# Re-spacing of the per-position schedule (projection, PV, max, head-transpose and stats slots) across the engines of the AdaLN attention and channel-mix kernel

A Trainium2 kernel in raw Bass, reviewed for correctness before it was run.

## The reference

~~~python
import numpy as np
import jax
import jax.numpy as jnp
def _softmax(x, axis=-1):
    return jax.nn.softmax(x, axis=axis)
def _gelu(x):
    return jax.nn.gelu(x, approximate=True)
def _silu(x):
    return jax.nn.silu(x)
def _sigmoid(x):
    return jax.nn.sigmoid(x)
def _layernorm(x, axis=-1, eps=1e-05):
    m = jnp.mean(x, axis=axis, keepdims=True)
    v = jnp.var(x, axis=axis, keepdims=True)
    return (x - m) / jnp.sqrt(v + eps)
def _scatter_add(tgt, idx, src, axis=0):
    return tgt.at[idx].add(src)
def _segment_sum(src, seg, n):
    return jax.ops.segment_sum(src, seg, n)
kernel_name = 'mk_adaln_d1_jaxref_r4_6e475c'
def setup_inputs(seed: int=0):
    np.random.seed(seed)
    _w = jnp.asarray
    def _L0_attn_setup():
        import jax, jax.numpy as jnp
        import numpy as np
        import math
        B, T, E, H = (4, 512, 256, 16)
        D = E // H
        rng = jax.random.key(seed)
        k1, k2, k3, k4, k5 = jax.random.split(rng, 5)
        scale_w = 1.0 / math.sqrt(E)
        return {'query': jax.random.normal(k1, (B, T, E), jnp.float32), 'key': jax.random.normal(k2, (B, T, E), jnp.float32), 'value': jax.random.normal(k3, (B, T, E), jnp.float32), 'in_proj_weight': jax.random.normal(k4, (3 * E, E), jnp.float32) * scale_w, 'out_proj_weight': jax.random.normal(k5, (E, E), jnp.float32) * scale_w}
    _L0_attn_in = _L0_attn_setup()
    def _L0_ffn_setup():
        import jax, jax.numpy as jnp
        import numpy as np
        DIM = 256
        def _reference_tuple_inner(x, W_r, W_k, W_v, mu_r, mu_k):
            B, T, C = x.shape
            x_prev = jnp.concatenate([jnp.zeros((B, 1, C), x.dtype), x[:, :-1, :]], axis=1)
            xr = mu_r * x + (1.0 - mu_r) * x_prev
            xk = mu_k * x + (1.0 - mu_k) * x_prev
            r = jax.nn.sigmoid(jnp.einsum('btc,dc->btd', xr, W_r))
            k = jnp.einsum('btc,dc->btd', xk, W_k)
            k_act = jnp.square(jax.nn.relu(k))
            out = r * jnp.einsum('btc,dc->btd', k_act, W_v)
            new_state = x[:, -1, :]
            return (out, new_state)
        key = jax.random.key(seed)
        ks = jax.random.split(key, 6)
        B, T, C = (8, 512, DIM)
        x = jax.random.normal(ks[0], (B, T, C), dtype=jnp.float32)
        s = 1.0 / np.sqrt(C)
        W_r = jax.random.uniform(ks[1], (C, C), jnp.float32, -s, s)
        W_k = jax.random.uniform(ks[2], (C, C), jnp.float32, -s, s)
        W_v = jax.random.uniform(ks[3], (C, C), jnp.float32, -s, s)
        mu_r = jax.random.uniform(ks[4], (C,), jnp.float32)
        mu_k = jax.random.uniform(ks[5], (C,), jnp.float32)
        return {'x': x, 'W_r': W_r, 'W_k': W_k, 'W_v': W_v, 'mu_r': mu_r, 'mu_k': mu_k}
    _L0_ffn_in = _L0_ffn_setup()
    _L0_c = _w((lambda *s: np.random.randn(*s).astype(np.float32) * 0.05)(16, 256))
    _L0_wmod = _w((lambda *s: np.random.randn(*s).astype(np.float32) * 0.05)(256, 6 * 256) * 256 ** (-0.5))
    _d = {'L0_attn_query': _L0_attn_in['query'], 'L0_attn_key': _L0_attn_in['key'], 'L0_attn_value': _L0_attn_in['value'], 'L0_attn_in_proj_weight': _L0_attn_in['in_proj_weight'], 'L0_attn_out_proj_weight': _L0_attn_in['out_proj_weight'], 'L0_ffn_W_r': _L0_ffn_in['W_r'], 'L0_ffn_W_k': _L0_ffn_in['W_k'], 'L0_ffn_W_v': _L0_ffn_in['W_v'], 'L0_ffn_mu_r': _L0_ffn_in['mu_r'], 'L0_ffn_mu_k': _L0_ffn_in['mu_k'], 'L0_c': _L0_c, 'L0_wmod': _L0_wmod}
    _x0 = _d['L0_attn_query']
    _d['L0_attn_query'] = jax.random.normal(jax.random.fold_in(jax.random.key(seed), 1), (16, 512, 256), dtype=_x0.dtype)
    del _x0
    return _d
def reference(L0_attn_query, L0_attn_key, L0_attn_value, L0_attn_in_proj_weight, L0_attn_out_proj_weight, L0_ffn_W_r, L0_ffn_W_k, L0_ffn_W_v, L0_ffn_mu_r, L0_ffn_mu_k, L0_c, L0_wmod):
    def _L0_attn_ref(query, key, value, in_proj_weight, out_proj_weight):
        import jax, jax.numpy as jnp
        import numpy as np
        import math
        B, T, E, H = (4, 512, 256, 16)
        D = E // H
        b, t, e = query.shape
        qkv = jnp.einsum('bte,fe->btf', query, in_proj_weight).reshape(b, t, 3, H, D)
        q = jnp.transpose(qkv[:, :, 0], (0, 2, 1, 3))
        k = jnp.transpose(qkv[:, :, 1], (0, 2, 1, 3))
        v = jnp.transpose(qkv[:, :, 2], (0, 2, 1, 3))
        q = q / math.sqrt(D)
        scores = jnp.einsum('bhqd,bhkd->bhqk', q, k)
        pos = jnp.arange(t)
        causal = pos[:, None] >= pos[None, :]
        scores = jnp.where(causal[None, None], scores, jnp.float32(-jnp.inf))
        attn = jax.nn.softmax(scores, axis=-1)
        out = jnp.einsum('bhqk,bhkd->bhqd', attn, v)
        out = jnp.transpose(out, (0, 2, 1, 3)).reshape(b, t, e)
        out = jnp.einsum('bte,fe->btf', out, out_proj_weight)
        return out
    def _L0_ffn_ref(x, W_r, W_k, W_v, mu_r, mu_k):
        import jax, jax.numpy as jnp
        import numpy as np
        DIM = 256
        def _reference_tuple_inner(x, W_r, W_k, W_v, mu_r, mu_k):
            B, T, C = x.shape
            x_prev = jnp.concatenate([jnp.zeros((B, 1, C), x.dtype), x[:, :-1, :]], axis=1)
            xr = mu_r * x + (1.0 - mu_r) * x_prev
            xk = mu_k * x + (1.0 - mu_k) * x_prev
            r = jax.nn.sigmoid(jnp.einsum('btc,dc->btd', xr, W_r))
            k = jnp.einsum('btc,dc->btd', xk, W_k)
            k_act = jnp.square(jax.nn.relu(k))
            out = r * jnp.einsum('btc,dc->btd', k_act, W_v)
            new_state = x[:, -1, :]
            return (out, new_state)
        return _reference_tuple_inner(x, W_r, W_k, W_v, mu_r, mu_k)[0]
    x = L0_attn_query
    mod = (_silu(L0_c) @ L0_wmod).reshape(L0_c.shape[0], 6, 1, -1)
    sa, ca, ga, sb, cb, gb = (mod[:, 0], mod[:, 1], mod[:, 2], mod[:, 3], mod[:, 4], mod[:, 5])
    ga = (2 * (ga >= 0) - 1) * jnp.maximum(jnp.abs(ga), 0.25)
    gb = (2 * (gb >= 0) - 1) * jnp.maximum(jnp.abs(gb), 0.25)
    h = _layernorm(x, axis=-1) * (1 + ca) + sa
    x = x + ga * _L0_attn_ref(h, L0_attn_key, L0_attn_value, L0_attn_in_proj_weight, L0_attn_out_proj_weight)
    h = _layernorm(x, axis=-1) * (1 + cb) + sb
    x = x + gb * _L0_ffn_ref(h, L0_ffn_W_r, L0_ffn_W_k, L0_ffn_W_v, L0_ffn_mu_r, L0_ffn_mu_k)
    return x
_drawn_inputs = setup_inputs
def setup_inputs(seed=0):
    import zlib
    import numpy as np
    out = dict(_drawn_inputs(seed))
    spreads = {}
    factors = {'L0_ffn_W_r': 8.0,
     'L0_ffn_W_k': 3.019,
     'L0_ffn_W_v': 2.766,
     'L0_ffn_mu_r': 8.0,
     'L0_ffn_mu_k': 5.004}
    for name, (base, spread) in spreads.items():
        noise = np.random.default_rng([zlib.crc32(name.encode()), seed]).standard_normal(out[name].shape)
        drawn = base * np.exp(spread * noise) if base else spread * noise
        out[name] = jnp.asarray(drawn.astype(out[name].dtype))
    for name, factor in factors.items():
        out[name] = (out[name] * factor).astype(out[name].dtype)
    return out
~~~

## The kernel before

This version passed the check below.

Parts that the change does not touch are left out, as marked.

~~~python
import concourse.bass as bass
from concourse import mybir
from contextlib import ExitStack
def adaln_attention_channel_mix_kernel(nc, x, qk_w, v_w, o_w, r_w, k_w, c_w, mu_r, mu_k, cond, mod_w, out):
    f32, bf16, i32 = mybir.dt.float32, mybir.dt.bfloat16, mybir.dt.int32
    ALU, ACT, AX = mybir.AluOpType, mybir.ActivationFunctionType, mybir.AxisListType
    B, T, E = x.shape
    P = 128
    TT = T // P
    EC = E // P
    H, D = 16, 16
    HS = P // D
    SL = H // HS
    HG = 4
    GS = HS // HG
    CT = 32
    NPC = 3
    KQ = 6 * D
    KS = KQ + 2
    RING = 4
    HT = sum(T - kb * P for kb in range(TT))
    SCALE = 1.0 / D ** 0.5
    EPS = 1e-5
    RSQRT_SEED = float(0x5f3759df)
    NEWTON = 3
    STATS_STEPS = 4 + 3 * NEWTON
    NEG = -1e30
    UM = 11
    UE = 10
    KBO = [0, T, 2 * T, T + 384]
    QR, KR = [(0, 3, 0), (3, 2, 0), (5, 1, 0)], [(0, 0), (1, 0), (2, 0), (3, 1), (4, 1), (5, 2)]
    NPOS = GS * UM
    PV_BEFORE, PV_THIS = 2, 14
    MAX_ENDS, MAXT_AT = 15, 16
    STATS1_AT, NORM1_AT, XNT_AT = 1, 2, (4, 5)
    QK_AT = (6, 2)
    HEADT_AT, ATTNT_AT, OUT_AT, NORM2_AT = (3, 5, 7, 9), (11, 13), (15, 17), 19
    XN2T_AT, DIFF_AT, MIX_AT, KEY_AT, REC_AT, VAL_AT = (1, 3), 4, (6, 7), (9, 11), (13, 15), (18, 20)
    def max_units(k):
        return range(min(NPOS, NPOS * k // MAX_ENDS), min(NPOS, NPOS * (k + 1) // MAX_ENDS))
    gate_dram = nc.dram_tensor("gate_rows", [B, 2 * E], f32, kind="Internal").ap()
    modc_dram = nc.dram_tensor("mod_columns", [B, P, 8], f32, kind="Internal").ap()
    q_dram = nc.dram_tensor("q_pieces", [RING, NPC, P, T], bf16, kind="Internal").ap()
    k_dram = nc.dram_tensor("k_pieces", [RING, NPC, P, T], bf16, kind="Internal").ap()
    m_dram = nc.dram_tensor("max_pieces", [RING, 2, HS, T], bf16, kind="Internal").ap()
    ctx = ExitStack()
    with ctx:
        def sb(name, shape, dt=f32):
            return ctx.enter_context(nc.sbuf_tensor(name, shape, dt))
        def sem(name):
            return ctx.enter_context(nc.semaphore(name))
        qk_sb = sb("qk_sb", [P, EC, 2 * E])
        v_sb = sb("v_sb", [P, EC, E])
        o_sb = sb("o_sb", [P, EC, E])
        r_sb = sb("r_sb", [P, EC, E])
        k_sb = sb("k_sb", [P, EC, E])
        c_sb = sb("c_sb", [P, EC, E])
        og_sb = sb("og_sb", [P, EC, E])
        cg_sb = sb("cg_sb", [P, EC, E])
        mu_sb = sb("mu_sb", [P, 2, EC])
        gate_sb = sb("gate_sb", [P, 2 * E])
        mpre = sb("mpre", [P, 8])
        mpost = sb("mpost", [P, 8])
        ident = sb("ident", [P, P])
        identb = sb("identb", [P, P], bf16)
        nidentb = sb("nidentb", [P, P], bf16)
        maskb = sb("maskb", [P, P], bf16)
        xin = sb("xin", [P, TT, E])
        st1 = sb("st1", [P, TT, 6])
        mv1 = sb("mv1", [P, TT, 2])
        nwt = sb("nwt", [P, 4, TT])
        rs1 = sb("rs1", [P, TT])
        nm1 = sb("nm1", [P, TT])
        hT = sb("hT", [P, EC, T])
        qsp = sb("qsp", [P, NPC, T], bf16)
        ksp = sb("ksp", [P, NPC, T], bf16)
        Qs = [sb(f"Qs{r}", [KS, HS, T], bf16) for r in range(RING)]
        Ks = [sb(f"Ks{r}", [KS, HS, T], bf16) for r in range(RING)]
        Va = [sb(f"Va{r}", [P, TT, HS, CT]) for r in range(RING)]
        rmax = sb("rmax", [P, TT, HS])
        mT = sb("mT", [HS, 2, T], bf16)
        PT = [sb(f"PT{g}", [P, HG, HT]) for g in range(GS)]
        oT = sb("oT", [P, SL * GS, T])
        pool_mark = sb("pool_mark", [P, 1])
        rec = sb("rec", [P, H])
        attn = sb("attn", [P, TT, E])
        aT = sb("aT", [P, EC, T])
        x1 = sb("x1", [P, TT, E])
        st2 = sb("st2", [P, TT, 6])
        mv2 = sb("mv2", [P, TT, 2])
        rs2 = sb("rs2", [P, TT])
        nm2 = sb("nm2", [P, TT])
        h2 = sb("h2", [P, EC, T + 1])
        xr = sb("xr", [P, EC, T])
        xk = sb("xk", [P, EC, T])
        ka = sb("ka", [P, EC, T])
        y = sb("y", [P, TT, E])
        mod_sb = sb_view(PT[0], P, EC, 6 * E)
        cond_sb = y[:, 0, 0:EC * B].rearrange("p (c b) -> p c b", c=EC)
        th_sb = y[:, 1, 0:EC * B].rearrange("p (c b) -> p c b", c=EC)
        sT = y[:, 2, 0:EC * B].rearrange("p (c b) -> p c b", c=EC)
        gr = [xr[0:B, 0, :], xr[0:B, 1, :], xk[0:B, 0, :], xk[0:B, 1, :]]
        modc = ka[:, 0, 0:B * 8].rearrange("p (b k) -> p b k", k=8)
        def bank(name):
            return ctx.enter_context(nc.psum_tensor(name, [P, 512], f32))
        ES = [bank(f"scores{i}") for i in range(2)]
        MX = [bank(f"maxed{i}") for i in range(2)]
        OT = [bank(f"pv{i}") for i in range(2)]
        PA = bank("pre_bank")
        PB = bank("post_bank")
# ... lines 111 to 194 left out
        def _(sp):
# ... lines 196 to 249 left out
            def half(b, par, i, first, last):
# ... lines 251 to 258 left out
                if i == 0:
                    max_rows(n + 1, ring(par, 1))
                elif not last:
                    max_rows(n + 1, ring(1 - par, 0))
            def epilogue():
# ... lines 264 to 267 left out
        def _(pe):
# ... lines 269 to 288 left out
            def xn_transpose(b, c):
# ... lines 290 to 297 left out
                last.then_inc(xnT_full, 1)
            def project_piece(b, i, which, j):
                n = SL * b + i
                full, piece, sp_tile = (q_full, q_piece, qsp) if which == 0 else (k_full, k_piece, ksp)
                if j == 0:
                    if which == 1:
                        pe.wait_ge(q_piece, NPC * (n + 1))
                    elif i == 0:
                        pe.wait_ge(hT_done, EC * (b + 1))
                    else:
# ... lines 308 to 314 left out
                else:
                    pe.wait_ge(piece, NPC * n + j)
                    last = mm(PA[:, :], nidentb[:, :], sp_tile[:, j - 1, :], start=False, stop=True,
                              skip_group_check=True)
# ... lines 319 to 369 left out
                last.then_inc(pv_full, 1)
            def head_transpose(b, t):
                if t == 0:
                    pe.wait_ge(oT_done, SL * GS * (b + 1))
                    if later(2 * b):
                        pe.wait_ge(y_done, 2 * b)
                else:
                    pe.wait_ge(attn_done, TT * b + t)
                for g in range(SL * GS):
                    last = nc.tensor.transpose(PB[:, g * P:(g + 1) * P], oT[:, g, t * P:(t + 1) * P], ident[:, :])
                last.then_inc(oTT_full, 1)
            def attn_transpose(b, c):
                if c == 0:
                    pe.wait_ge(attn_done, TT * (b + 1))
                else:
                    pe.wait_ge(aT_done, EC * b + c)
                for t in range(TT):
                    last = nc.tensor.transpose(PB[:, t * P:(t + 1) * P], attn[:, t, c * P:(c + 1) * P], ident[:, :])
                last.then_inc(aT_full, 1)
            def token_product(actT, w, j):
                for t in (2 * j, 2 * j + 1):
                    for c in range(EC):
                        last = mm(PB[:, (t % 2) * E:(t % 2 + 1) * E], actT[:, c, t * P:(t + 1) * P], w[:, c, :],
                                  start=(c == 0), stop=(c == EC - 1))
                return last
            def out_project(b, j):
                if j == 0:
                    pe.wait_ge(aT_done, EC * (b + 1))
                    pe.wait_ge(gates_folded, 2 * b + 1)
                else:
                    pe.wait_ge(x1_done, 2 * b + j)
                token_product(aT, og_sb, j).then_inc(o_full, 1)
            def xn2_transpose(b, c):
                if c == 0:
                    pe.wait_ge(xn2_ready, b + 1)
                else:
                    pe.wait_ge(h2_done, EC * b + c)
                for t in range(TT):
                    last = nc.tensor.transpose(PB[:, t * P:(t + 1) * P], attn[:, t, c * P:(c + 1) * P], ident[:, :])
                last.then_inc(xn2T_full, 1)
            def key_project(b, co):
                if co == 0:
                    pe.wait_ge(mixed, 2 * b + 1)
                else:
                    pe.wait_ge(relu_done, EC * b + co)
                for c in range(EC):
                    last = mm(PB[:, :], k_sb[:, c, co * P:(co + 1) * P], xk[:, c, :],
                              start=(c == 0), stop=(c == EC - 1))
                last.then_inc(kp_full, 1)
            def receptance_project(b, j):
                if j == 0:
                    pe.wait_ge(mixed, 2 * b + 2)
                    pe.wait_ge(relu_done, EC * (b + 1))
                else:
                    pe.wait_ge(tanh_done, 2 * b + j)
                token_product(xr, r_sb, j).then_inc(rp_full, 1)
            def value_project(b, j):
                if j == 0:
                    pe.wait_ge(tanh_done, 2 * (b + 1))
                    pe.wait_ge(act_done, EC * (b + 1))
                    pe.wait_ge(gates_folded, 2 * b + 2)
                else:
                    pe.wait_ge(y_done, 2 * b + j)
                token_product(ka, cg_sb, j).then_inc(vp_full, 1)
            def pre_step(b, i, k):
                k0 = QK_AT[i]
                if i == 0 and k in XNT_AT:
                    xn_transpose(b, XNT_AT.index(k))
                if k0 <= k < k0 + 3:
                    project_piece(b, i, 0, k - k0)
                elif k0 + 3 <= k < k0 + 6:
                    project_piece(b, i, 1, k - k0 - 3)
                elif k == k0 + 6:
                    project_v(SL * b + i, i)
            def post_step(b, i, k):
                if i == 0:
                    if k in HEADT_AT:
                        head_transpose(b, HEADT_AT.index(k))
                    elif k in ATTNT_AT:
                        attn_transpose(b, ATTNT_AT.index(k))
                    elif k in OUT_AT:
                        out_project(b, OUT_AT.index(k))
                else:
                    if k in XN2T_AT:
                        xn2_transpose(b, XN2T_AT.index(k))
                    elif k in KEY_AT:
                        key_project(b, KEY_AT.index(k))
                    elif k in REC_AT:
                        receptance_project(b, REC_AT.index(k))
                    elif k in VAL_AT:
                        value_project(b, VAL_AT.index(k))
            def prologue():
                for i in range(SL):
                    for k in range(NPOS):
                        pre_step(0, i, k)
                for u in range(GS * UM):
                    max_unit(0, 0, u)
                max_transpose(0)
            def half(b, par, i, first, last):
                n = SL * b + i
                r, rn = ring(par, i), ring(par, 1) if i == 0 else ring(1 - par, 0)
                for k in range(NPOS):
                    g, u = divmod(k, UM)
                    if i == 0 or not last:
                        for m in max_units(k):
                            max_unit(n + 1, rn, m)
                    if u < UE:
                        score_unit(n, r, UE * g + u)
                    if k == PV_BEFORE and not (first and i == 0):
                        pv(n - 1, (r - 1) % RING, 1)
                    if k == PV_THIS:
                        pv(n, r, 0)
                    if not last:
                        pre_step(b + 1, i, k)
                    if k == MAXT_AT and (i == 0 or not last):
                        max_transpose(n + 1)
                    if not first:
                        post_step(b - 1, i, k)
            def epilogue():
                pv(SL * B - 1, RING - 1, 1)
                for i in range(SL):
                    for k in range(NPOS):
                        post_step(B - 1, i, k)
            slots(pe, prologue, half, epilogue)
        @block.scalar
        def _(act):
            fn = nc.scalar.activation
            act.wait_ge(cond_loaded, 32)
            fn(th_sb, cond_sb, ACT.Tanh, scale=0.5).then_inc(th_ready, 1)
            def norm1(b):
                act.wait_ge(rstd1_ready, b + 1)
                for t in range(TT):
                    last = fn(xin[:, t, :], xin[:, t, :], ACT.Identity, bias=nm1[:, t:t + 1], scale=rs1[:, t:t + 1])
                last.then_inc(xn1_ready, 1)
            def modulate1(b, c):
                act.wait_ge(xnT_full, EC * b + c + 1)
                act.wait_ge(mpre_loaded, 16 * (b + 1))
                if c == 0:
                    if later(SL * b):
                        act.wait_ge(v_full, SL * b)
                fn(hT[:, c, :], PA[:, :], ACT.Identity, bias=mpre[:, c:c + 1], scale=mpre[:, EC + c:EC + c + 1])\
                    .then_inc(hT_done, 1)
            def piece(n, which, j):
                full, done, tile, stored = ((q_full, q_piece, qsp, q_stored) if which == 0 else
                                            (k_full, k_piece, ksp, k_stored))
                act.wait_ge(full, NPC * n + j + 1)
                if j == 0:
                    if later(16 * n):
                        act.wait_ge(stored, 16 * n)
                fn(tile[:, j, :], PA[:, :], ACT.Copy).then_inc(done, 1)
            def max_piece(n):
                act.wait_ge(mT_full, n + 1)
                if later(16 * n):
                    act.wait_ge(m_stored, 16 * n)
                fn(mT[:, 0, :], PA[0:HS, :], ACT.Copy, scale=-1.0).then_inc(m1_ready, 1)
            def exp_unit(n, u):
                g, v = divmod(u, UE)
                act.wait_ge(sc_full, GS * UE * n + u + 1)
                if v == 0:
                    if later(GS * n + g - 1):
                        act.wait_ge(pv_full, GS * n + g - 1)
                pair, w = divmod(v, 5)
                if w < 4:
                    h, part = 2 * pair + w // 2, w % 2
                    fn(PT[g][:, h, part * T:(part + 1) * T], ES[u % 2][:, :], ACT.Exp, scale=SCALE)\
                        .then_inc(exp_done, 1)
                else:
                    fn(PT[g][:, 2 * pair:2 * pair + 2, 2 * T:HT], ES[u % 2][:, :].rearrange("p (h q) -> p h q", h=2),
                       ACT.Exp, scale=SCALE).then_inc(exp_done, 1)
            def take_pv(n, b, i, g):
                act.wait_ge(pv_full, GS * n + g + 1)
                if later(TT * b):
                    act.wait_ge(oTT_full, TT * b)
                fn(oT[:, GS * i + g, :], OT[g][:, :], ACT.Copy).then_inc(oT_done, 1)
            def take_attn(b, c):
                act.wait_ge(aT_full, EC * b + c + 1)
                fn(aT[:, c, :], PB[:, :], ACT.Copy).then_inc(aT_done, 1)
            def norm2(b):
                act.wait_ge(rstd2_ready, b + 1)
                for t in range(TT):
                    last = fn(attn[:, t, :], x1[:, t, :], ACT.Identity, bias=nm2[:, t:t + 1], scale=rs2[:, t:t + 1])
                last.then_inc(xn2_ready, 1)
            def modulate2(b, c):
                act.wait_ge(xn2T_full, EC * b + c + 1)
                if later(2 * b):
                    act.wait_ge(mixed, 2 * b)
                fn(h2[:, c, 1:T + 1], PB[:, :], ACT.Identity, bias=mpost[:, 4 + c:5 + c],
                   scale=mpost[:, 6 + c:7 + c]).then_inc(h2_done, 1)
            def relu(b, c):
                act.wait_ge(kp_full, EC * b + c + 1)
                if later(2 * b):
                    act.wait_ge(vp_full, 2 * b)
                fn(ka[:, c, :], PB[:, :], ACT.Relu).then_inc(relu_done, 1)
            def receptance(b, j):
                act.wait_ge(rp_full, 2 * b + j + 1)
                if later(16 * b):
                    act.wait_ge(out_stored, 16 * b)
                fn(y[:, 2 * j:2 * j + 2, :], PB[:, :].rearrange("p (t e) -> p t e", t=2), ACT.Tanh, scale=0.5)\
                    .then_inc(tanh_done, 1)
            def pre_step(b, i, k):
                k0 = QK_AT[i]
                if i == 0 and k == NORM1_AT:
                    norm1(b)
                if i == 0 and k in XNT_AT:
                    modulate1(b, XNT_AT.index(k))
                if k in (k0, k0 + 2):
                    piece(SL * b + i, 0, k - k0)
                elif k in (k0 + 3, k0 + 5):
                    piece(SL * b + i, 1, k - k0 - 3)
            def post_step(b, i, k):
                if i == 0:
                    if k in ATTNT_AT:
                        take_attn(b, ATTNT_AT.index(k))
                    elif k == NORM2_AT:
                        norm2(b)
                else:
                    if k in XN2T_AT:
                        modulate2(b, XN2T_AT.index(k))
                    elif k in KEY_AT:
                        relu(b, KEY_AT.index(k))
                    elif k in REC_AT:
                        receptance(b, REC_AT.index(k))
            def prologue():
                for i in range(SL):
                    for k in range(NPOS):
                        pre_step(0, i, k)
                max_piece(0)
            def half(b, par, i, first, last):
                n = SL * b + i
                for k in range(NPOS):
                    g, u = divmod(k, UM)
                    if u < UE:
                        exp_unit(n, UE * g + u)
                    if k == PV_BEFORE and not (first and i == 0):
                        if i == 0:
                            take_pv(n - 1, b - 1, 1, 1)
                        else:
                            take_pv(n - 1, b, 0, 1)
                    if k == PV_THIS:
                        take_pv(n, b, i, 0)
                    if not last:
                        pre_step(b + 1, i, k)
                    if k == MAXT_AT and (i == 0 or not last):
                        max_piece(n + 1)
                    if not first:
                        post_step(b - 1, i, k)
            def epilogue():
                take_pv(SL * B - 1, B - 1, 1, 1)
                for i in range(SL):
                    for k in range(NPOS):
                        post_step(B - 1, i, k)
            slots(act, prologue, half, epilogue)
        @block.vector
        def _(dve):
            v = nc.vector
            v.memset(h2[:, :, 0:1], 0.0)
            for r in range(RING):
                v.memset(Va[r][:, :, :, D:CT], 1.0)
            for r in range(RING):
                last = v.memset(Ks[r][KQ:KS, :, :], 1.0)
            last.then_inc(bf_ready, 1)
            dve.wait_ge(th_ready, 1)
            v.scalar_tensor_tensor(out=sT, in0=th_sb, scalar=1.0, in1=cond_sb, op0=ALU.add, op1=ALU.mult)\
                .then_inc(silu_ready, 1)
            dve.wait_ge(modc_full, 1)
            for k in range(4):
                src = PA[:, EC * k * B:EC * (k + 1) * B].rearrange("p (c b) -> p b c", c=EC)
                last = v.tensor_scalar(modc[:, :, EC * k:EC * (k + 1)], src, 0.5, float(k % 2), ALU.mult, ALU.add)
                if k >= 2:
                    last.then_inc(modc_ready, 1)
            dve.wait_ge(gate_full, 1)
            v.tensor_scalar(gr[0], PB[0:B, :], 0.5, None, ALU.mult).then_inc(gate_step, 1)
            dve.wait_ge(gate_step, 1)
            v.tensor_scalar(gr[1], gr[0], -1.0, None, ALU.mult).then_inc(gate_step, 1)
# ... lines 644 to 675 left out
                v.scalar_tensor_tensor(out=nm[:, :], in0=mv[:, :, 0], scalar=-1.0, in1=rs[:, :], op0=ALU.mult,
                                       op1=ALU.mult).then_inc(ready, 1)
            def stats1(b):
                dve.wait_ge(x_loaded, 16 * (b + 1))
                if later(b):
                    dve.wait_ge(xn1_ready, b)
                stats(b, xin, st1, mv1, rs1, nm1, stats1_step, rstd1_ready)
            def piece(n, which, j):
                full, done, tile = (q_full, q_piece, qsp) if which == 0 else (k_full, k_piece, ksp)
                dve.wait_ge(full, NPC * n + j + 1)
                v.tensor_copy(tile[:, j, :], PA[:, :]).then_inc(done, 1)
            def take_v(n, r):
                dve.wait_ge(v_full, n + 1)
                if later(GS * (n - RING + 1)):
                    dve.wait_ge(pv_full, GS * (n - RING + 1))
                v.tensor_copy(Va[r][:, :, :, 0:D], PA[:, :].rearrange("p (t h d) -> p t h d", t=TT, h=HS))\
                    .then_inc(v_done, 1)
            def max_unit(n, u):
                dve.wait_ge(max_full, GS * UM * n + u + 1)
                if u == 0:
                    if later(n):
                        dve.wait_ge(mT_full, n)
                h0, nh, qb = max_parts(u)
                w = (qb + 1) * P
                v.reduce_max(rmax[:, qb, h0:h0 + nh], MX[u % 2][:, 0:nh * w].rearrange("p (h k) -> p h k", h=nh),
                             axis=AX.X).then_inc(max_read, 1)
            def max_piece(n):
                dve.wait_ge(m1_ready, n + 1)
                dve.wait_ge(mT_full, n + 1)
                v.scalar_tensor_tensor(out=mT[:, 1, :], in0=PA[0:HS, :], scalar=-1.0, in1=mT[:, 0, :], op0=ALU.mult,
                                       op1=ALU.subtract).then_inc(m2_ready, 1)
            def normalise(b, t):
                dve.wait_ge(oTT_full, TT * b + t + 1)
                heads = PB[:, :].rearrange("p (h c) -> p h c", c=CT)
                v.reciprocal(rec[:, :], heads[:, :, D]).then_inc(rec_ready, 1)
                dve.wait_ge(rec_ready, TT * b + t + 1)
                if t == 0:
                    if later(EC * b):
                        dve.wait_ge(xn2T_full, EC * b)
                v.tensor_tensor(attn[:, t, :].rearrange("p (h d) -> p h d", d=D), heads[:, :, 0:D],
                                rec[:, :].unsqueeze(2).to_broadcast([P, H, D]), ALU.mult).then_inc(attn_done, 1)
            def add_attention(b, j):
                dve.wait_ge(o_full, 2 * b + j + 1)
                dve.wait_ge(post_loaded, 48 * (b + 1))
                v.tensor_tensor(x1[:, 2 * j:2 * j + 2, :], PB[:, :].rearrange("p (t e) -> p t e", t=2),
                                x1[:, 2 * j:2 * j + 2, :], ALU.add).then_inc(x1_done, 1)
            def stats2(b):
                dve.wait_ge(x1_done, 2 * (b + 1))
                if later(b):
                    dve.wait_ge(xn2_ready, b)
                stats(b, x1, st2, mv2, rs2, nm2, stats2_step, rstd2_ready)
            def mix(b, which, dst):
                dve.wait_ge(diff_done, b + 1)
                dve.wait_ge(rp_full, 2 * b)
                for c in range(EC):
                    last = v.scalar_tensor_tensor(out=dst[:, c, :], in0=aT[:, c, :], scalar=mu_sb[:, which, c:c + 1],
                                                  in1=h2[:, c, 0:T], op0=ALU.mult, op1=ALU.add)
                last.then_inc(mixed, 1)
            def gate_value(b, j):
                dve.wait_ge(vp_full, 2 * b + j + 1)
                dve.wait_ge(tanh_done, 2 * b + j + 1)
                yj = y[:, 2 * j:2 * j + 2, :]
                v.scalar_tensor_tensor(out=yj, in0=yj, scalar=1.0, in1=PB[:, :].rearrange("p (t e) -> p t e", t=2),
                                       op0=ALU.add, op1=ALU.mult).then_inc(y_done, 1)
            def pre_step(b, i, k, r):
                k0 = QK_AT[i]
                n = SL * b + i
                if i == 0 and k == STATS1_AT:
                    stats1(b)
                if k == k0 + 1:
                    piece(n, 0, 1)
                elif k == k0 + 4:
                    piece(n, 1, 1)
                elif k == k0 + 6:
                    take_v(n, r)
            def post_step(b, i, k):
                if i == 0:
                    if k in HEADT_AT:
                        normalise(b, HEADT_AT.index(k))
                    elif k in OUT_AT:
                        add_attention(b, OUT_AT.index(k))
                        if k == OUT_AT[-1]:
                            stats2(b)
                else:
                    if k == MIX_AT[0]:
                        mix(b, 1, xk)
                    elif k == MIX_AT[1]:
                        mix(b, 0, xr)
                    elif k in VAL_AT:
                        gate_value(b, VAL_AT.index(k))
            dve.wait_ge(weights_loaded, 16 * 8)
            def prologue():
                for i in range(SL):
                    for k in range(NPOS):
                        pre_step(0, i, k, i)
                for u in range(GS * UM):
                    max_unit(0, u)
                max_piece(0)
            def half(b, par, i, first, last):
                n = SL * b + i
                for k in range(NPOS):
                    if i == 0 or not last:
                        for m in max_units(k):
                            max_unit(n + 1, m)
                    if not last:
                        pre_step(b + 1, i, k, ring(1 - par, i))
                    if k == MAXT_AT and (i == 0 or not last):
                        max_piece(n + 1)
                    if not first:
                        post_step(b - 1, i, k)
            def epilogue():
                for i in range(SL):
                    for k in range(NPOS):
                        post_step(B - 1, i, k)
            slots(dve, prologue, half, epilogue)
        @block.gpsimd
        def _(pool):
            g_ = nc.gpsimd
            g_.memset(ident[:, :], 0.0)
            g_.memset(pool_mark[:, :], 0.0)
            g_.memset(maskb[:, :], 0.0).then_inc(zeros_ready, 1)
            pool.wait_ge(zeros_ready, 1)
            g_.affine_select(out=ident[:, :], in_=ident[:, :], compare_op=ALU.not_equal, fill=1.0, base=0,
                             pattern=[[-1, P]], channel_multiplier=1).then_inc(ident_ready, 1)
            g_.affine_select(out=maskb[:, :], in_=maskb[:, :], compare_op=ALU.is_ge, fill=NEG, base=0,
                             pattern=[[-1, P]], channel_multiplier=1)
            pool.wait_ge(ident_ready, 1)
            g_.tensor_copy(identb[:, :], ident[:, :])
            g_.tensor_scalar(nidentb[:, :], ident[:, :], -1.0, None, ALU.mult).then_inc(const_ready, 1)
            pool.wait_ge(weights_loaded, 16 * 8)
            def mask(n, g):
                pool.wait_ge(exp_done, UE * (GS * n + g + 1))
                g_.tensor_tensor(pool_mark[:, :], pool_mark[:, :], pool_mark[:, :], ALU.mult)
                for kb in range(TT):
                    blk = PT[g][:, :, KBO[kb]:KBO[kb] + P]
                    g_.affine_select(out=blk, in_=blk, compare_op=ALU.is_ge, fill=0.0, base=0,
                                     pattern=[[0, HG], [1, P]], channel_multiplier=-1).then_inc(masked, 1)
            def fold_gates(b):
                pool.wait_ge(post_loaded, 48 * (b + 1))
                if later(2 * b):
                    pool.wait_ge(o_full, 2 * b)
                ga = gate_sb[:, 0:E].unsqueeze(1).to_broadcast([P, EC, E])
                gb = gate_sb[:, E:2 * E].unsqueeze(1).to_broadcast([P, EC, E])
                g_.tensor_tensor(og_sb[:, :, :], o_sb[:, :, :], ga, ALU.mult).then_inc(gates_folded, 1)
                if later(2 * b):
                    pool.wait_ge(vp_full, 2 * b)
                g_.tensor_tensor(cg_sb[:, :, :], c_sb[:, :, :], gb, ALU.mult).then_inc(gates_folded, 1)
            def diff(b):
                pool.wait_ge(h2_done, EC * (b + 1))
                pool.wait_ge(o_full, 2 * (b + 1))
                g_.tensor_tensor(aT[:, :, :], h2[:, :, 1:T + 1], h2[:, :, 0:T], ALU.subtract)\
                    .then_inc(diff_done, 1)
            def square(b, c):
                pool.wait_ge(relu_done, EC * b + c + 1)
                g_.tensor_tensor(ka[:, c, :], ka[:, c, :], ka[:, c, :], ALU.mult).then_inc(act_done, 1)
            def finish(b):
                pool.wait_ge(y_done, 2 * (b + 1))
                g_.tensor_tensor(y[:, :, :], y[:, :, :], x1[:, :, :], ALU.add).then_inc(out_added, 1)
                pool.wait_ge(out_added, b + 1)
                pool.dma_start(out[b].rearrange("(t p) e -> p t e", p=P), y[:, :, :]).then_inc(out_stored, 16)
            def post_step(b, i, k):
                if i == 0:
                    if k == 4:
                        fold_gates(b)
                else:
                    if k == DIFF_AT:
                        diff(b)
                    elif k in KEY_AT:
                        square(b, KEY_AT.index(k))
                    elif k == VAL_AT[-1]:
                        finish(b)
            def prologue():
                pass
            def half(b, par, i, first, last):
                n = SL * b + i
                for k in range(NPOS):
                    if k == 10:
                        mask(n, 0)
                    if not first:
                        post_step(b - 1, i, k)
                    if k == 21:
                        mask(n, 1)
            def epilogue():
                for i in range(SL):
                    for k in range(NPOS):
                        post_step(B - 1, i, k)
            slots(pool, prologue, half, epilogue)
def sb_view(tile, P, a, n):
    flat = tile[:, :, :].rearrange("p a b -> p (a b)")
    return flat[:, 0:a * n].rearrange("p (a n) -> p a n", a=a)
def bcast_rows(dram, b, P):
    return dram[b].unsqueeze(0).to_broadcast([P, dram.shape[1]])
def max_parts(u):
    g, v = divmod(u, 11)
    if v < 8:
        return 4 * g + v // 2, 1, 3 - v % 2
    if v < 10:
        return 4 * g + 2 * (v - 8), 2, 1
    return 4 * g, 4, 0
def score_parts(u):
    pair, w = divmod(u, 5)
    if w < 4:
        h = 2 * pair + w // 2
        return [(h, 0)] if w % 2 == 0 else [(h, 1), (h, 3)]
    return [(2 * pair, 2), (2 * pair + 1, 2)]
def kernel(**inputs):
    import numpy as _np
    import concourse.bacc as _bacc
    from concourse import mybir as _mybir
    from concourse.bass_utils import run_bass_kernel_spmd as _run
    a = {k: _np.asarray(v) for k, v in inputs.items()}
    E, D, H = 256, 16, 16
    in_w = a["L0_attn_in_proj_weight"].T
    qk = in_w[:, 0:2 * E].reshape(E, 2, 2, H // 2, D).transpose(0, 1, 2, 4, 3).reshape(E, 2 * E)
    arrays = {
        "x": a["L0_attn_query"], "qk_w": qk, "v_w": in_w[:, 2 * E:3 * E], "o_w": a["L0_attn_out_proj_weight"].T,
        "r_w": a["L0_ffn_W_r"].T, "k_w": a["L0_ffn_W_k"].T, "c_w": a["L0_ffn_W_v"].T,
        "mu_r": a["L0_ffn_mu_r"].reshape(2, 128).T, "mu_k": a["L0_ffn_mu_k"].reshape(2, 128).T,
        "cond": a["L0_c"].T, "mod_w": a["L0_wmod"],
    }
    arrays = {k: _np.ascontiguousarray(v) for k, v in arrays.items()}
    nc = _bacc.Bacc("TRN2", target_bir_lowering=False, num_devices=1)
    args = [nc.dram_tensor(k, v.shape, _mybir.dt.from_np(v.dtype), kind="ExternalInput").ap()
            for k, v in arrays.items()]
    out = nc.dram_tensor("out", a["L0_attn_query"].shape, _mybir.dt.float32, kind="ExternalOutput").ap()
    adaln_attention_channel_mix_kernel(nc, *args, out)
    r = _run(nc, [arrays], core_ids=[0])
    return r.results[0]["out"]
~~~

## The change

The change spreads the Q, K and V projection steps over more of the 22 positions of each half, so that the evacuations of `PA` by ScalarE and VectorE get slack between PE steps. Explicit tables `Q_AT`, `K_AT` and `V_AT` replace the single start `QK_AT`; PE and VectorE read all three, and ScalarE reads `Q_AT` and `K_AT`. The PV, max-transpose, head-transpose, attention-transpose, output-projection and norm slots are shifted to balance the halves. On GpSimd, the second mask now goes ahead of the last post step of a half, and `finish` moves to the final position.

~~~diff
--- before.py
+++ after.py
@@ -29,13 +29,15 @@
     UE = 10
     KBO = [0, T, 2 * T, T + 384]
     QR, KR = [(0, 3, 0), (3, 2, 0), (5, 1, 0)], [(0, 0), (1, 0), (2, 0), (3, 1), (4, 1), (5, 2)]
     NPOS = GS * UM
-    PV_BEFORE, PV_THIS = 2, 14
-    MAX_ENDS, MAXT_AT = 15, 16
-    STATS1_AT, NORM1_AT, XNT_AT = 1, 2, (4, 5)
-    QK_AT = (6, 2)
-    HEADT_AT, ATTNT_AT, OUT_AT, NORM2_AT = (3, 5, 7, 9), (11, 13), (15, 17), 19
+    PV_BEFORE, PV_THIS = 3, 13
+    MAX_ENDS, MAXT_AT = 15, 17
+    STATS1_AT, NORM1_AT, XNT_AT = 0, 2, (4, 5)
+    Q_AT = ((6, 8, 9), (2, 4, 6))
+    K_AT = ((11, 13, 14), (8, 10, 12))
+    V_AT = (15, 14)
+    HEADT_AT, ATTNT_AT, OUT_AT, NORM2_AT = (2, 4, 6, 7), (10, 12), (14, 16), 20
     XN2T_AT, DIFF_AT, MIX_AT, KEY_AT, REC_AT, VAL_AT = (1, 3), 4, (6, 7), (9, 11), (13, 15), (18, 20)
     def max_units(k):
         return range(min(NPOS, NPOS * k // MAX_ENDS), min(NPOS, NPOS * (k + 1) // MAX_ENDS))
     gate_dram = nc.dram_tensor("gate_rows", [B, 2 * E], f32, kind="Internal").ap()
@@ -431,16 +433,15 @@
                 else:
                     pe.wait_ge(y_done, 2 * b + j)
                 token_product(ka, cg_sb, j).then_inc(vp_full, 1)
             def pre_step(b, i, k):
-                k0 = QK_AT[i]
                 if i == 0 and k in XNT_AT:
                     xn_transpose(b, XNT_AT.index(k))
-                if k0 <= k < k0 + 3:
-                    project_piece(b, i, 0, k - k0)
-                elif k0 + 3 <= k < k0 + 6:
-                    project_piece(b, i, 1, k - k0 - 3)
-                elif k == k0 + 6:
+                elif k in Q_AT[i]:
+                    project_piece(b, i, 0, Q_AT[i].index(k))
+                elif k in K_AT[i]:
+                    project_piece(b, i, 1, K_AT[i].index(k))
+                elif k == V_AT[i]:
                     project_v(SL * b + i, i)
             def post_step(b, i, k):
                 if i == 0:
                     if k in HEADT_AT:
@@ -566,17 +567,16 @@
                     act.wait_ge(out_stored, 16 * b)
                 fn(y[:, 2 * j:2 * j + 2, :], PB[:, :].rearrange("p (t e) -> p t e", t=2), ACT.Tanh, scale=0.5)\
                     .then_inc(tanh_done, 1)
             def pre_step(b, i, k):
-                k0 = QK_AT[i]
                 if i == 0 and k == NORM1_AT:
                     norm1(b)
-                if i == 0 and k in XNT_AT:
+                elif i == 0 and k in XNT_AT:
                     modulate1(b, XNT_AT.index(k))
-                if k in (k0, k0 + 2):
-                    piece(SL * b + i, 0, k - k0)
-                elif k in (k0 + 3, k0 + 5):
-                    piece(SL * b + i, 1, k - k0 - 3)
+                elif k in Q_AT[i] and k != Q_AT[i][1]:
+                    piece(SL * b + i, 0, Q_AT[i].index(k))
+                elif k in K_AT[i] and k != K_AT[i][1]:
+                    piece(SL * b + i, 1, K_AT[i].index(k))
             def post_step(b, i, k):
                 if i == 0:
                     if k in ATTNT_AT:
                         take_attn(b, ATTNT_AT.index(k))
@@ -737,17 +737,16 @@
                 yj = y[:, 2 * j:2 * j + 2, :]
                 v.scalar_tensor_tensor(out=yj, in0=yj, scalar=1.0, in1=PB[:, :].rearrange("p (t e) -> p t e", t=2),
                                        op0=ALU.add, op1=ALU.mult).then_inc(y_done, 1)
             def pre_step(b, i, k, r):
-                k0 = QK_AT[i]
                 n = SL * b + i
                 if i == 0 and k == STATS1_AT:
                     stats1(b)
-                if k == k0 + 1:
+                if k == Q_AT[i][1]:
                     piece(n, 0, 1)
-                elif k == k0 + 4:
+                elif k == K_AT[i][1]:
                     piece(n, 1, 1)
-                elif k == k0 + 6:
+                elif k == V_AT[i]:
                     take_v(n, r)
             def post_step(b, i, k):
                 if i == 0:
                     if k in HEADT_AT:
@@ -841,21 +840,21 @@
                     if k == DIFF_AT:
                         diff(b)
                     elif k in KEY_AT:
                         square(b, KEY_AT.index(k))
-                    elif k == VAL_AT[-1]:
+                    elif k == NPOS - 1:
                         finish(b)
             def prologue():
                 pass
             def half(b, par, i, first, last):
                 n = SL * b + i
                 for k in range(NPOS):
                     if k == 10:
                         mask(n, 0)
+                    if k == NPOS - 1:
+                        mask(n, 1)
                     if not first:
                         post_step(b - 1, i, k)
-                    if k == 21:
-                        mask(n, 1)
             def epilogue():
                 for i in range(SL):
                     for k in range(NPOS):
                         post_step(B - 1, i, k)
~~~

## The check

The check is the build for the chip, then a run in the instruction-level simulator with its race detector on. The run must end, and the outputs must be finite and agree with the reference within bounds. The ways it can end:

A. it passes
B. a data race: two accesses to the same memory (SBUF, PSUM or DRAM) that nothing orders, a PSUM bank conflict among them
C. a semaphore race: a wait that different increments can meet, or an increment or clear that is not ordered with a wait and can change what the wait sees
D. deadlock or hang: instructions wait on each other for ever, whether the build finds the cycle, the simulator stops, or the run times out
E. NaN or inf turns up in an output or on the way
F. wrong values: finite, but they differ from the reference by more than the check allows
G. a read of memory that was never written or still holds another tile's data, or an access out of bounds
H. the build refuses the kernel: no space, an operand or instruction that the hardware rules do not allow, or a check of the builder such as low-precision accumulation
I. the chip stops the program with an error

## The review, before the run

Each engine executes its own stream in order, and only semaphores connect the streams. Moving a step to another position is therefore safe only if no wait is placed ahead of the work that satisfies it in the same stream. That makes order within a stream the main risk of this change.

**PV against head transpose (least trusted).** `head_transpose(b, 0)` begins with `pe.wait_ge(oT_done, SL * GS * (b + 1))`. That is four increments per batch, one per `take_pv`. In PE's `half`, the fourth PV of batch b-1 is `pv(n - 1, (r - 1) % RING, 1)`, issued in half (b, 0) at `k == PV_BEFORE`. The head transpose of batch b-1 is issued in the same half at `HEADT_AT[0]`.

Before the change these positions were 2 and 3, so the PV came first. Now `PV_BEFORE` is 3 and `HEADT_AT` starts at 2, which reverses them.

Counting `oT_done` with real numbers:
- Half (0,0) skips the before-slot (`not (first and i == 0)`) and runs pv(0,0), giving 1.
- Half (0,1) runs pv(0,1) and pv(1,0), giving 3.
- Half (1,0), k = 2: PE runs its score unit and then `post_step(0, 0, 2)`, which waits for `oT_done >= 4`.

The fourth increment is ScalarE's `take_pv(1, 0, 1, 1)`. It waits for `pv_full >= GS * n + g + 1`, which is 4. The fourth `pv_full` comes only from PE's pv(1,1) at k = 3, behind the blocked wait.

ScalarE also stalls at k = 3, because `exp_unit` precedes `take_pv` there. It needs `sc_full` from PE's k = 3 score unit. VectorE stops in `normalise(0, 0)` on `oTT_full`, and GpSimd stops at a later wait. No other engine increments `pv_full` or `oT_done`, so the cycle is closed on the first trip with `not first`.

**PA order.** For i = 0, PE uses 4,5 (xn transposes), 6,8,9 (Q), 11,13,14 (K), 15 (V), 17 (max transpose). For i = 1 it uses 2,4,6, 8,10,12, 14, 17. This is the same sequence as before, and ScalarE and VectorE keep matching orders. The chain on `q_full`/`q_piece`, `k_full`/`k_piece` and `v_full` is unchanged. Safe.

**New `elif` chains.** On PE and ScalarE the `XNT_AT` and `NORM1_AT` tests carry `i == 0`. Positions 2 and 4 of i = 1 therefore still reach the Q branch. For i = 0, {4,5}, {6,8,9}, {11,13,14} and {15} are disjoint, and position 2 is free. No step is dropped. ScalarE takes pieces 0 and 2, and VectorE takes piece 1.

**Max path.** `max_units` still ends at k = 14, and the transpose at 17 follows it on PE, ScalarE and VectorE. Safe.

**PT and Va reuse.** `exp_unit` for g = 1 starts at k = 11 and needs `pv_full >= 2n`. PV at 3 supplies that. g = 0 needs 2n-1, already produced in the previous half. `take_v` for group n+2 needs 2(n-1), also already produced. Safe.

**PV_THIS at 13.** `mask(n, 0)` at Pool k = 10 needs only the ten exp units of positions 0 to 9. Safe.

**PB order.** For i = 0 the sequence is 2,4,6,7, 10,12, 14,16, with matching consumers. It is consistent apart from its start lying before the PV.

**GpSimd tail.** `mask(n, 1)` before `finish` at k = 21 needs exp units that end at k = 20 and does not depend on `finish`. Safe.

**stats1 at 0.** It still waits on `x_loaded` and `xn1_ready`. Safe.

**Numerics, shapes and dtypes.** No arithmetic, operand or tile changes, so nothing new is read unwritten. The steps in the two halves before the stall keep their waits and their order on `PA`, so no race should be reported earlier.

Chances: A 2%, B 1%, C 1%, D 94%, E 0%, F 1%, G 0%, H 1%, I 0%.

Forecast: D

## The result

The version deadlocked.

~~~text
DeadlockException: Deadlock detected!
simulate(): machine quiescent with 12 timeline(s) still parked — deadlock:
  core 0 I-194: parked on SemWait { wait: SyncWait { sync_type: semaphore, id: 122, ant_name: Some("q_piece"), wait_mode: sem_ge_reg, wait_value: None, wait_reg: Some("SP_tmp_191") }, receive_overhead_ns: 0 }
  core 0 I-3209: parked on SemWait { wait: SyncWait { sync_type: semaphore, id: 137, ant_name: Some("sc_full"), wait_mode: sem_ge_reg, wait_value: None, wait_reg: Some("Activation_tmp_3206") }, receive_overhead_ns: 8 }
  core 0 I-4331: parked on SemWait { wait: SyncWait { sync_type: semaphore, id: 144, ant_name: Some("oTT_full"), wait_mode: sem_ge_reg, wait_value: None, wait_reg: Some("DVE_tmp_4328") }, receive_overhead_ns: 7 }
  core 0 I-4334: parked on DeviceAcquire { device: Engine { engine: DVE, component: WAIT_STAGE }, role: OTHER, parts: DeviceParts { mask: 65535, mode: 0 } }
  core 0 I-5329: parked on SemWait { wait: SyncWait { sync_type: semaphore, id: 138, ant_name: Some("exp_done"), wait_mode: sem_ge_reg, wait_value: None, wait_reg: Some("Pool_tmp_5326") }, receive_overhead_ns: 35 }
  core 0 I-5330: parked on DeviceAcquire { device: Engine { engine: Pool, component: WAIT_STAGE }, role: OTHER, parts: DeviceParts { mask: 65535, mode: 0 } }
  core 0 I-5331: parked on DeviceAcquire { device: Engine { engine: Pool, component: WAIT_STAGE }, role: OTHER, parts: DeviceParts { mask: 65535, mode: 0 } }
  core 0 I-5332: parked on DeviceAcquire { device: Engine { engine: Pool, component: WAIT_STAGE }, role: OTHER, parts: DeviceParts { mask: 65535, mode: 0 } }
  core 0 I-5333: parked on DeviceAcquire { device: Engine { engine: Pool, component: WAIT_STAGE }, role: OTHER, parts: DeviceParts { mask: 65535, mode: 0 } }
  core 0 I-5579: parked on DeviceAcquire { device: Engine { engine: Activation, component: WAIT_STAGE }, role: OTHER, parts: DeviceParts { mask: 65535, mode: 0 } }
  core 0 I-5617: parked on DeviceAcquire { device: Engine { engine: Pool, component: WAIT_STAGE }, role: OTHER, parts: DeviceParts { mask: 65535, mode: 0 } }
  core 0 I-990: parked on SemWait { wait: SyncWait { sync_type: semaphore, id: 141, ant_name: Some("oT_done"), wait_mode: sem_ge_reg, wait_value: None, wait_reg: Some("PE_tmp_986") }, receive_overhead_ns: 12 }
  Core 0: PE waits for ACT, ACT waits for PE.
  The program has branches, so an instruction said to be still to come may never run.
[cut]
~~~

## The repair

A later version passed the same check. Against the failing version:

~~~diff
--- before.py
+++ after.py
@@ -24,25 +24,25 @@
     RSQRT_SEED = float(0x5f3759df)
     NEWTON = 3
     STATS_STEPS = 4 + 3 * NEWTON
     NEG = -1e30
     UM = 11
     UE = 10
     KBO = [0, T, 2 * T, T + 384]
     QR, KR = [(0, 3, 0), (3, 2, 0), (5, 1, 0)], [(0, 0), (1, 0), (2, 0), (3, 1), (4, 1), (5, 2)]
     NPOS = GS * UM
-    PV_BEFORE, PV_THIS = 3, 13
+    PV_BEFORE, PV_THIS = 2, 13
     MAX_ENDS, MAXT_AT = 15, 17
     STATS1_AT, NORM1_AT, XNT_AT = 0, 2, (4, 5)
     Q_AT = ((6, 8, 9), (2, 4, 6))
     K_AT = ((11, 13, 14), (8, 10, 12))
     V_AT = (15, 14)
-    HEADT_AT, ATTNT_AT, OUT_AT, NORM2_AT = (2, 4, 6, 7), (10, 12), (14, 16), 20
+    HEADT_AT, ATTNT_AT, OUT_AT, NORM2_AT = (3, 5, 7, 8), (10, 12), (14, 16), 20
     XN2T_AT, DIFF_AT, MIX_AT, KEY_AT, REC_AT, VAL_AT = (1, 3), 4, (6, 7), (9, 11), (13, 15), (18, 20)
     def max_units(k):
         return range(min(NPOS, NPOS * k // MAX_ENDS), min(NPOS, NPOS * (k + 1) // MAX_ENDS))
     gate_dram = nc.dram_tensor("gate_rows", [B, 2 * E], f32, kind="Internal").ap()
     modc_dram = nc.dram_tensor("mod_columns", [B, P, 8], f32, kind="Internal").ap()
     q_dram = nc.dram_tensor("q_pieces", [RING, NPC, P, T], bf16, kind="Internal").ap()
     k_dram = nc.dram_tensor("k_pieces", [RING, NPC, P, T], bf16, kind="Internal").ap()
     m_dram = nc.dram_tensor("max_pieces", [RING, 2, HS, T], bf16, kind="Internal").ap()
     ctx = ExitStack()
~~~

## Which parts matter

Each of these was run through the same check:

- only the part of the repair at lines 33 to 33 (from `PV_BEFORE, PV_THIS = 3, 13`) of the failing version: passed the check
- only the part of the repair at lines 39 to 39 (from `HEADT_AT, ATTNT_AT, OUT_AT, NORM2_AT = (2, 4, 6, 7), (10, 12), (14, 16`) of the failing version: passed the check

## Why

The fault is the pairing of two table lines:

- `PV_BEFORE, PV_THIS = 3, 13`
- `HEADT_AT, ATTNT_AT, OUT_AT, NORM2_AT = (2, 4, 6, 7), (10, 12), (14, 16), 20`

Before the change these positions were 2 for the PV and 3 for the first head transpose. Now the head transpose comes first.

**Code order on PE.** In `half`, one position runs `score_unit`, then the PV test, then `pre_step`, then `post_step`. Take half i = 0 of batch b, with `first` false.
- k = 2: score unit, then `post_step(b - 1, 0, 2)`, which is `head_transpose(b - 1, 0)`. This is the waiter.
- k = 3: score unit, then `pv(n - 1, (r - 1) % RING, 1)`. This is the work the waiter needs, and it stands later in the same stream.

**Code order on ScalarE.** At k = 3, `exp_unit` comes first and `take_pv(n - 1, b - 1, 1, 1)` follows it.

**The count.** `head_transpose` waits for `oT_done, SL * GS * (b + 1)`. For batch 0 that is 4.
- Half (0,0) skips its before-slot and takes one PV, so `oT_done` is 1.
- Half (0,1) takes two more, so it is 3.
- The fourth is `take_pv(1, 0, 1, 1)`, which waits for `pv_full` of 4. That value comes from the PV at PE's k = 3.

**The cycle.** PE at k = 2 waits for ScalarE to raise `oT_done` to 4. ScalarE has reached `exp_unit` at k = 3. It waits for PE to raise `sc_full` to 2·20 + 3 + 1 = 44, but PE has issued 43. Even without that wait, `take_pv` could not pass, because its PV is also behind PE's blocked wait.

The message agrees: PE is parked on `oT_done`, Activation on `sc_full`, and the tool prints "PE waits for ACT, ACT waits for PE."

The other waits follow from the cycle:
- VectorE's `oTT_full` is `normalise` at k = 2.
- Pool's `exp_done` fits `mask(n, 0)` at k = 10.
- SP's `q_piece` needs evacuations that come later in the streams.

**The repair.** It changes two lines, and each alone passed.
- With `PV_BEFORE` at 2 and the first head transpose at 2, both fall in one position, where the PV test stands before `post_step`.
- With `PV_BEFORE` at 3 and `HEADT_AT` starting at 3, the same holds.

Both therefore put the fourth PV back ahead of the wait that needs it. They cure the cycle and do not merely quiet the tool. The full repair sets the two one position apart, at 2 and 3, which the single-line runs show is not needed to pass the check.

In the second line only the first entry bears on this cycle. The moves to 5, 7 and 8 were not run apart from it. `ATTNT_AT`, `OUT_AT` and `NORM2_AT` keep their values.

The Q, K and V tables, the `elif` chains, the `MAXT_AT` and `STATS1_AT` moves and the reordered `mask` and `finish` all stay in the passing versions. They are not the cause.

**Not settled.** The message prints `wait_value: None`, so the numbers 4 and 44 come from the code alone. The bodies of `slots`, `score_unit` and `pv` are left out. That the stall falls in half (1,0) rests on reading `first` as the first batch.

## On a chip

The fault would hang a chip too, because PE and ScalarE each wait for a semaphore that only the other's blocked stream can raise. The Trainium skill's "Debugging Trainium Hangs" page lists an unsatisfiable set of semaphore waits as a cause of kernel hangs. No run on a chip is shown.

## The review in hindsight

The review named the cause and the right letter. The deciding step was to compare the two positions after the change: "Now `PV_BEFORE` is 3 and `HEADT_AT` starts at 2, which reverses them." It then counted `oT_done` through 1 and 3 against a wait of 4, and found the fourth increment behind PE's own blocked wait.

Its side predictions match the parked list: ScalarE on `sc_full`, VectorE on `oTT_full` and GpSimd at a later wait. The parts it called safe, such as the Q, K and V tables, the max path and the GpSimd tail, remain in the passing repair.

One small gap is that it placed the stall in half (1,0) without saying that this relies on the left-out `slots`, which sets `first`. The conclusion does not depend on which batch it is.

## What to carry to other kernels

When step positions in a hand-written multi-engine schedule move, list for each engine the order of its own steps. Check that no wait stands ahead of work in the same stream that its semaphore depends on, also through another engine. Two steps given the same position are still ordered by the statements inside the loop body, and here that was enough to pass. Compare positions across tables, including those for work carried over from the previous half or batch.
